# A change to a kernel

A Trainium2 kernel in raw Bass. Each change is traced through the code before it is run; then its result is given, and at the end why.

## The inputs

From the reference program:

~~~python
kernel_name = 'mk_seq_postln_d1_jaxref_r8_0fd8a5'
~~~

The reference program's inputs, by name, type and shape:

~~~text
L0_attn_x: float32 [32, 256, 128]
L0_attn_Ws: float32 [16, 128]
L0_attn_bs: float32 [16]
L0_attn_Wi: float32 [16, 128]
L0_attn_bi: float32 [16]
L0_attn_Wo: float32 [128, 16]
L0_attn_bo: float32 [128]
L0_attn_Wg: float32 [128, 128]
L0_attn_bg: float32 [128]
L0_attn_ln_w: float32 [128]
L0_attn_ln_b: float32 [128]
L0_attn_A: float32 [16, 16]
L0_ffn_gate_w: float32 [8, 128]
L0_ffn_gate_b: float32 [8]
L0_ffn_w1: float32 [8, 128, 176]
L0_ffn_b1: float32 [8, 176]
L0_ffn_w3: float32 [8, 128, 176]
L0_ffn_b3: float32 [8, 176]
L0_ffn_w2: float32 [8, 176, 128]
L0_ffn_b2: float32 [8, 128]
L0_ffn_sw1: float32 [128, 176]
L0_ffn_sb1: float32 [176]
L0_ffn_sw3: float32 [128, 176]
L0_ffn_sb3: float32 [176]
L0_ffn_sw2: float32 [176, 128]
L0_ffn_sb2: float32 [128]
~~~

## The kernel

This version passes the check below. Parts that the changes do not touch are left out, as marked.

~~~python
import concourse.bass as bass
from concourse import mybir
from contextlib import ExitStack
def rnn_gate_moe_block(nc, x, Ws, bs, Wi, bi, Wo, bo, Wg, bg, ln_w, ln_b, A,
                       gate_w, gate_b, w1, b1, w3, b3, w2, b2, sw1, sb1, sw3, sb3, sw2, sb2, out):
    fp32, bf16, int32 = mybir.dt.float32, mybir.dt.bfloat16, mybir.dt.int32
    ALU, ACT, AX = mybir.AluOpType, mybir.ActivationFunctionType, mybir.AxisListType
    B, S, D = x.shape
    N = A.shape[0]
    E, _, H = w1.shape
    P = 128
    STEPS = 16
    TOK = B * STEPS
    Q = TOK // P
    TILES = S // STEPS
# ... lines 16 to 19 left out
    CHUNKS = (16,)
    FIRST = [sum(CHUNKS[:c]) for c in range(len(CHUNKS))]
    LAST = [FIRST[c] + CHUNKS[c] - 1 for c in range(len(CHUNKS))]
    PAGE, HALF = 2 * P, 2
    PAGES = [(2 * TOK * t + E * (PAGE - 1)) // PAGE for t in CHUNKS]
    STRIDE = [TOK * t + PAGE for t in CHUNKS]
    ROW = D + 2
    DEST, GAIN = D, D + 1
    SLOTS_OUT = 2 * TOK * TILES
    W1A, W3A, WB, W2A, W2B, WIDE = 0, P, 2 * P, 3 * P, 4 * P, 5 * P
    BIAS = WB + REST
    REST3 = 64
    ONE, LARGE = 64, 64.0
# ... lines 33 to 39 stand in the diff
                 mid_norm1=25, second=26, x1T=26, x1T_out=27, logits=28, logits_out=28, shared=30),
        15: dict(AT, og=17, ogT=18, x1=18, mid_stats=19, mid_root0=20, mid_root1=20, mid_root2=21, mid_root3=21, mid_norm0=22,
                 mid_norm1=23, second=23, x1T=24, x1T_out=25, logits=26, logits_out=26, shared=28)}
    GROUPS = [(0, 1), (2, 3), (4, 5), (6, 7), (8, 9), (10, 11), (12, 13), (14,), (15,)]
    ROUTE = dict(top=43, tanh=44, exp=47, score=48, best=50, take=52, choose=54, rank=58, place=61, weigh=64, count=64, table=65, scatter=64)
    ROUTE_LATE = {
        13: dict(top=38, tanh=39, exp=40, score=41, best=42, take=43, choose=44, rank=46, place=48, weigh=49, count=49, table=50, scatter=49),
        14: dict(top=34, tanh=34, exp=35, score=36, best=37, take=38, choose=38, rank=39, place=40, weigh=41, count=41, table=42, scatter=41),
        15: dict(top=27, tanh=27, exp=28, score=29, best=30, take=31, choose=31, rank=32, place=32, weigh=33, count=33, table=34, scatter=33)}
# ... lines 49 to 62 stand in the diff
    def event(what, n, after=0):
        found = [k for k in range(TILES) if at(what, k) == n - after]
        return found[0] if found else None
    def group(what, n):
        found = [b for b in range(len(GROUPS)) if routed(what, b) == n]
        return found[0] if found else None
    def group_of(k):
        return next(b for b, tiles in enumerate(GROUPS) if k in tiles)
    def chunk_of(k):
        return max(c for c in range(len(CHUNKS)) if FIRST[c] <= k)
    def closes(b):
        return GROUPS[b][-1] in LAST
    def lay_out_units():
        start = {}
        for k in range(TILES - 1):
# ... lines 78 to 92 stand in the diff
    SHARED_UNIT = {unit[2:4]: u for u, unit in enumerate(UNITS) if unit[1] == "shared"}
    UNIT_OF_PAGE = {unit[2]: u for u, unit in enumerate(UNITS) if unit[1] == "page"}
    BASE_PAGE = [sum(PAGES[:c]) for c in range(len(CHUNKS))]
    HELD = [(at("x1T", k), at("x1T_out", k) + 1) for k in range(TILES)]
# ... lines 97 to 152 left out
                n = max(n, SLOT[UNIT_OF_PAGE[j - NX]]["send"])
            LOAD_AT.append(max(n, LOAD_AT[-1]) if LOAD_AT else n)
    SUM_AT = {}
# ... lines 156 to 162 stand in the diff
    def summed(n, after):
        return SUM_SLOT.get(n - after)
    BEGIN, END = -48, max(SUM_AT.values()) + 14
    def scatters(n):
        found = []
        for b, tiles in enumerate(GROUPS):
# ... lines 169 to 174 left out
    ov = out.rearrange("b (k tq q) d -> k b tq (q d)", tq=STEPS // Q, q=Q)
    with ExitStack() as ctx:
        def sb(name, shape, dt=fp32):
            return ctx.enter_context(nc.sbuf_tensor(name, shape, dt))
        def pb(name, shape=(P, TOK)):
            return ctx.enter_context(nc.psum_tensor(name, list(shape), fp32))
        def sem(name):
            return ctx.enter_context(nc.semaphore(name))
        xs = [nc.dram_tensor(f"xs{c}", (E * STRIDE[c] + PAGE, ROW), fp32).ap() for c in range(len(CHUNKS))]
        ys = nc.dram_tensor("ys", (SLOTS_OUT + PAGE, D), fp32).ap()
        packed = nc.dram_tensor("packed", (E, P, WIDE), fp32).ap()
        ident = sb("ident", [P, P])
# ... lines 187 to 196 left out
        pad = sb("pad", [P, HALF, ROW])
# ... lines 198 to 205 left out
        wsiT, woT, wgT, aT = sb("wsiT", [D, P]), sb("woT", [P, D]), sb("wgT", [D, D]), sb("aT", [P, P])
# ... lines 207 to 212 left out
        xt = [sb(f"xt{i}", [P, Q, D]) for i in range(NT)]
        xn = sb("xn", [P, Q, D])
        xnT = [sb(f"xnT{i}", [D, TOK]) for i in range(2)]
# ... lines 216 to 218 left out
        x1r = [sb(f"x1r{i}", [P, Q, D]) for i in range(2)]
        x1 = sb("x1", [P, NE * 2 * Q, ROW])
        x1T = [[sb(f"x1T{h}_{i}", [D, PAGE]) for i in range(n)] for h, n in enumerate((NS, TILES))]
        yb = [sb(f"yb{k}", [P, Q, D]) for k in range(TILES)]
        NORMS = {"in": 2, "mid": 2, "out": 3}
        stats = {w: [sb(f"stats_{w}{i}", [P, Q, 6]) for i in range(NORMS[w])] for w in NORMS}
        mv = {w: [sb(f"mv_{w}{i}", [P, Q, 2]) for i in range(NORMS[w])] for w in NORMS}
        ve = {w: [sb(f"ve_{w}{i}", [P, Q]) for i in range(NORMS[w])] for w in NORMS}
        rstd = {w: [sb(f"rstd_{w}{i}", [P, Q]) for i in range(NORMS[w])] for w in NORMS}
# ... lines 228 to 246 left out
        page_expert = [sb(f"page_expert{c}", [1, PAGES[c]], int32) for c in range(len(CHUNKS))]
        page_first = [sb(f"page_first{c}", [1, PAGES[c]], int32) for c in range(len(CHUNKS))]
        page_end = [sb(f"page_end{c}", [1, E], int32) for c in range(len(CHUNKS))]
        xp = [sb(f"xp{i}", [P, HALF, ROW]) for i in range(NX)]
        t3a, t3b = [sb(f"t3a{i}", [P, PAGE]) for i in range(2)], [sb(f"t3b{i}", [REST, PAGE]) for i in range(2)]
        z, hid = [sb(f"z{i}", [P, 2 * PAGE]) for i in range(2)], [sb(f"hid{i}", [P, 2 * PAGE]) for i in range(NH)]
# ... lines 253 to 263 stand in the diff
        biases_ready, packed_stored = sem("biases_ready"), sem("packed_stored")
        id_made, const_made, pool_step, consts_ready = sem("id_made"), sem("const_made"), sem("pool_step"), sem("consts_ready")
        setup_dve, setup_tr = sem("setup_dve"), sem("setup_tr")
        state_weights_ready, out_weights_ready = sem("state_weights_ready"), sem("out_weights_ready")
        x_loaded = [sem(f"x_loaded{i}") for i in range(NT)]
        bn_done = {w: sem(f"bn_done_{w}") for w in ("in", "mid", "out")}
        ve_ready = {w: sem(f"ve_ready_{w}") for w in ("in", "mid", "out")}
        mv_ready = {w: sem(f"mv_ready_{w}") for w in ("in", "mid", "out")}
        pool_r, root_step = {w: sem(f"pool_r_{w}") for w in ("in", "out")}, sem("root_step")
        shift_ready = {w: sem(f"shift_ready_{w}") for w in ("in", "mid", "out")}
        normed = {w: sem(f"normed_{w}") for w in ("in", "mid", "out")}
        xnT_ps, xnT_ready, gate_ps, gate_ready = sem("xnT_ps"), sem("xnT_ready"), sem("gate_ps"), sem("gate_ready")
        h_ps, h_ready, ho_ps, og_ready, ogT_ps = sem("h_ps"), sem("h_ready"), sem("ho_ps"), sem("og_ready"), sem("ogT_ps")
        v_ready, second_copied = sem("v_ready"), [sem(f"second_copied{i}") for i in range(NE)]
        half_kept = [sem(f"half_kept{i}") for i in range(NE)]
        x1T_ps, x1T_ready = sem("x1T_ps"), sem("x1T_ready")
        lg_ps, lg_ready, route_step, th_ready = sem("lg_ps"), sem("lg_ready"), sem("route_step"), sem("th_ready")
        held_ready, rank_ps, place_ready, gain_ready = sem("held_ready"), sem("rank_ps"), sem("place_ready"), sem("gain_ready")
        count_ps, table_step, table_ready = sem("count_ps"), sem("table_step"), sem("table_ready")
        dest_made, pad_made, pad_stored = sem("dest_made"), sem("pad_made"), sem("pad_stored")
        xs_scattered = [sem(f"xs_scattered{b}") for b in range(len(GROUPS))]
        xp_loaded, wp_loaded = [sem(f"xp_loaded{i}") for i in range(NX)], [sem(f"wp_loaded{i}") for i in range(NW)]
        xpT_ps, xpT_ready, w3_ps = sem("xpT_ps"), sem("xpT_ready"), sem("w3_ps")
        t3a_ready, t3b_ready = sem("t3a_ready"), sem("t3b_ready")
        za_ready, zb_ready, hid_ready, down_ps = sem("za_ready"), sem("zb_ready"), sem("hid_ready"), sem("down_ps")
# ... lines 289 to 294 stand in the diff
        def wait(eng, s, v):
            if v > 0:
                eng.wait_ge(s, v)
        def step_cols(t):
            tq, q = divmod(t, Q)
            return slice(q * P + tq, (q + 1) * P, STEPS // Q)
# ... lines 301 to 306 stand in the diff
            return x1T[h][k if h else k % NS][:, :]
# ... lines 308 to 314 stand in the diff
        @block.sync
        def _(sp):
            def one_row(v):
                return v.rearrange("(a d) -> a d", a=1)
            def load_x(k):
                if k >= NT:
                    sp.wait_ge(v_ready, k - NT + 1)
                sp.dma_start(xt[k % NT][:, :, :].rearrange("p q d -> p (q d)"), xv[k]).then_inc(x_loaded[k % NT], 16)
            load_x(0)
            for dst, src in ((ws_t, Ws), (wi_t, Wi), (a_t, A), (wg_t, Wg)):
                sp.dma_start(dst[:, :], src).then_inc(state_weights_loaded, 16)
            load_x(1)
            sp.wait_ge(rows_zeroed, 1)
            for dst, src in ((wo_t[:, :], Wo), (gw_t[:, :], gate_w), (woT[N:N + 1, :], one_row(bo))):
                sp.dma_start(dst, src).then_inc(out_weights_loaded, 16)
            load_x(2)
            for r, at, width, src, ssrc in ((0, 0, P, b1[:, 0:P], sb1[0:P]), (1, 0, P, b3[:, 0:P], sb3[0:P]),
                                            (2, 0, REST, b1[:, P:H], sb1[P:H]), (3, REST3, REST, b3[:, P:H], sb3[P:H])):
                sp.dma_start(brow[r * (E + 1):r * (E + 1) + E, at:at + width], src).then_inc(biases_loaded, 16)
                sp.dma_start(brow[r * (E + 1) + E:(r + 1) * (E + 1), at:at + width], one_row(ssrc)).then_inc(biases_loaded, 16)
            sp.dma_start(gb[:, :], gate_b.partition_broadcast(P)).then_inc(gate_b_loaded, 16)
            sp.wait_ge(weights_zeroed, 1)
            for at, width, wsrc, ssrc in ((W1A, P, w1[:, :, 0:P], sw1[:, 0:P]), (W3A, P, w3[:, :, 0:P], sw3[:, 0:P]),
                                          (WB, REST, w1[:, :, P:H], sw1[:, P:H]), (WB + REST3, REST, w3[:, :, P:H], sw3[:, P:H])):
                sp.dma_start(weights[:, E, at:at + width], ssrc).then_inc(weights_loaded, 16)
                sp.dma_start(weights[:, 0:E, at:at + width], wsrc.rearrange("e d h -> d e h")).then_inc(weights_loaded, 16)
            for at, lo, hi in ((W2A, 0, P), (W2B, P, H)):
                sp.dma_start(weights[0:hi - lo, E, at:at + D], sw2[lo:hi, :]).then_inc(weights_loaded, 16)
                sp.dma_start(weights[0:hi - lo, 0:E, at:at + D], w2[:, lo:hi, :].rearrange("e h d -> h e d")).then_inc(weights_loaded, 16)
            sp.dma_start(weights[ONE:ONE + 1, 0:E, W2B:W2B + D], b2.rearrange("(a e) d -> a e d", a=1)).then_inc(weights_loaded, 16)
# ... lines 345 to 351 stand in the diff
            def load_page(j, c):
                i = j - BASE_PAGE[c]
                if i == 0:
                    sp.wait_ge(pad_stored, 16 * (len(CHUNKS) + E * (c + 1)))
                    for b in range(group_of(FIRST[c]), group_of(LAST[c]) + 1):
                        sp.wait_ge(xs_scattered[b], scattered(b))
                if j == 0:
                    sp.wait_ge(packed_stored, 16)
                first = sp.value_load(page_first[c][0:1, i:i + 1], min_val=0, max_val=E * STRIDE[c])
                if j >= NX:
                    sp.wait_ge(y_scattered[j % NY], page_done(j - NX))
                sp.dma_start(xp[j % NX][:, :, :].rearrange("p h f -> p (h f)"),
                             xs[c][bass.ds(first, PAGE), :].rearrange("(p h) f -> p (h f)", h=HALF)).then_inc(xp_loaded[j % NX], 16)
                expert = sp.value_load(page_expert[c][0:1, i:i + 1], min_val=0, max_val=E - 1)
                if j >= NW:
                    sp.wait_ge(down_ps, UNIT_OF_PAGE[j - NW] + 1)
                sp.dma_start(wp[j % NW][:, :], packed[bass.ds(expert, 1)].rearrange("a p f -> (a p) f")).then_inc(wp_loaded[j % NW], 16)
            loads = [(LOAD_AT[j], j, c) for c in range(len(CHUNKS)) for j in range(BASE_PAGE[c], BASE_PAGE[c] + PAGES[c])]
            firsts = {k: c for c, k in enumerate(FIRST)}
            for n in range(BEGIN, END):
# ... lines 372 to 374 left out
                if n == 14:
                    sp.wait_ge(biases_ready, 1)
                    sp.wait_ge(weights_loaded, 16 * 14)
                    sp.dma_start(packed.rearrange("e p f -> p e f"), weights[:, 0:E, :]).then_inc(packed_stored, 16)
                    sp.wait_ge(pad_made, 3)
                    for c in range(len(CHUNKS)):
                        sp.dma_start(xs[c][E * STRIDE[c]:E * STRIDE[c] + PAGE, :].rearrange("(p h) f -> p (h f)", h=HALF),
                                     pad[:, :, :].rearrange("p h f -> p (h f)")).then_inc(pad_stored, 16)
# ... lines 383 to 387 left out
                k = summed(n, -2)
                if k is not None:
                    c = chunk_of(k)
                    if k in firsts:
                        for i in range(NY):
# ... lines 393 to 400 stand in the diff
                    sp.dma_start(x1_rows(k, 1), x1_rows(k, 0)).then_inc(second_copied[k % NE], 16)
                    if k >= APART:
                        sp.dma_start(yb[k][:, HALF:Q, :], x1_rows(k, 0)[:, HALF:Q, :]).then_inc(half_kept[k % NE], 16)
            for i in range(3):
                sp.wait_ge(out_stored[i], 16 * len(range(i, TILES, 3)))
        @block.gpsimd
        def _(g):
            g.memset(ident[:, :], 0.0).then_inc(pool_step, 1)
# ... lines 409 to 413 left out
            def constants():
                g.memset(bz[:, :, E:2 * E], FILLER)
                g.memset(best[:, :, 2:8], FILLER)
                g.memset(pad[:, :, 0:D], 0.0).then_inc(pad_made, 1)
                g.memset(pad[:, :, GAIN:ROW], 0.0).then_inc(pad_made, 1)
                g.iota(pad[:, :, DEST].bitcast(int32), pattern=[[1, HALF]], base=SLOTS_OUT, channel_multiplier=HALF).then_inc(pad_made, 1)
# ... lines 420 to 429 left out
                                base=-1, pattern=[[1, P]], channel_multiplier=-1).then_inc(consts_set, 1)
            def rsqrt(w, turn):
                i = turn % NORMS[w]
# ... lines 433 to 443 stand in the diff
                k = GROUPS[b][t]
                if i == 0:
                    g.wait_ge(gain_ready, b + 1)
# ... lines 447 to 453 left out
            def scatter_out(j):
                g.wait_ge(evacuated, UNIT_OF_PAGE[j] + 1)
# ... lines 456 to 460 left out
            for n in range(BEGIN, END):
# ... lines 462 to 467 left out
                if k is not None:
# ... lines 469 to 472 left out
                    g.iota(dest, pattern=[[1, 2], [2, Q]], base=2 * TOK * k, channel_multiplier=2 * Q).then_inc(dest_made, 1)
                for b, i in scatters(n):
                    scatter_in(b, i)
                for u, j in pages_at("send", n):
                    scatter_out(j)
# ... lines 478 to 486 stand in the diff
            for r, src in enumerate((bg, ln_w, ln_b, bs, bi)):
                act.dma_start(vrow[r:r + 1, 0:src.shape[0]], src.rearrange("(a d) -> a d", a=1)).then_inc(vectors_loaded, 16)
            act.wait_ge(const_made, 1)
            nc.scalar.activation(primer[:, :], neghalf[:, :], ACT.Silu)
            def normalize(w, turn, src, dst, groups):
# ... lines 492 to 501 stand in the diff
                return wp[UNITS[u][2] % NW][base:base + height, BIAS + col:BIAS + col + 1]
            def third_a(u):
                wait(act, za_ready, u - 1)
                act.wait_ge(w3_ps, u + 1)
                nc.scalar.activation(t3a[u % 2][:, :], p3[:, 0:PAGE], ACT.Identity, bias=bias_of(u, 1, P)).then_inc(t3a_ready, 1)
            def third_b(u):
                wait(act, zb_ready, u - 1)
# ... lines 509 to 511 left out
            def silu(u):
                wait(act, down_ps, u - NH + 1)
# ... lines 514 to 516 left out
            for n in range(BEGIN, END):
                if n == AT["xnT_out"]:
                    act.wait_ge(state_weights_ready, 1)
                if 0 <= n < STEPS * TILES:
                    k, t = divmod(n, STEPS)
                    c = step_cols(t)
                    act.wait_ge(h_ps, n + 1)
                    nc.scalar.activation(hT[k % 2][0:N, c], pu[k % 2][0:N, c], ACT.Tanh, bias=bu[:, 0:1]).then_inc(h_ready, 1)
                for q in range(Q):
# ... lines 526 to 532 stand in the diff
                    if k is not None:
                        act.wait_ge(xnT_ps, k + 1)
                        ins = nc.scalar.activation(xnT[k % 2][:, cols], pm[:, cols], ACT.Identity, scale=lnw, bias=lnb)
                        if h:
                            ins.then_inc(xnT_ready, 1)
                    k = event("gate_out", n, h)
                    if k is not None:
                        act.wait_ge(gate_ps, k + 1)
                        wait(act, og_ready, k - NG + 1)
                        ins = nc.scalar.activation(gth[k % NG][:, cols], pm[:, cols], ACT.Tanh, scale=0.5, bias=bgh[:, 0:1])
                        if h:
                            ins.then_inc(gate_ready, 1)
                    k = event("x1T_out", n, h)
                    if k is not None:
                        act.wait_ge(x1T_ps, k + 1)
                        if k >= NS and h == 0:
                            act.wait_ge(lg_ps, k - NS + 1)
                            act.wait_ge(wb_ps, SHARED_UNIT[k - NS, 0] + 1)
# ... lines 551 to 556 stand in the diff
                    j = Q * len(GROUPS[b])
                    nc.scalar.activation(ex8["th"][:, 0:j, :], ex8["ls"][:, 0:j, :], ACT.Tanh, scale=0.125).then_inc(th_ready, 1)
                for u, j in pages_at("xT", n):
# ... lines 560 to 562 left out
                    nc.scalar.activation(xpT[j % NP][:, :], pt[:, 0:PAGE], ACT.Identity).then_inc(xpT_ready, 1)
# ... lines 564 to 570 left out
                for h in range(2):
                    k = summed(n, 7 + h)
                    if k is not None:
# ... lines 574 to 585 stand in the diff
            def link(ins):
                count_of[0] += 1
                ins.then_inc(setup_dve, 1)
                v.wait_ge(setup_dve, count_of[0])
            tt = nc.vector.tensor_tensor
# ... lines 591 to 593 left out
            nc.vector.memset(ones[:, :], 1.0)
            nc.vector.memset(wsiT[:, :], 0.0)
            nc.vector.memset(aT[:, :], 0.0)
# ... lines 597 to 605 stand in the diff
                tt(out=bu[:, :], in0=bsc, in1=bic, op=ALU.add)
                nc.vector.tensor_scalar(out=bgh[:, :], in0=bgc, scalar1=0.5, scalar2=None, op0=ALU.mult)
                nc.vector.tensor_copy(wsiT[:, 0:N], t[:, 0:N])
                nc.vector.tensor_copy(wgT[:, :], t[:, 144:144 + D])
                nc.vector.tensor_copy(aT[0:N, 0:N], t[0:N, 272:272 + N]).then_inc(state_weights_ready, 1)
# ... lines 611 to 627 left out
            def expert_biases():
                v.wait_ge(weights_loaded, 16 * 14)
                v.wait_ge(setup_tr, 3)
                nc.vector.tensor_scalar(out=weights[ONE:ONE + 1, :, W2B:W2B + D], in0=weights[ONE:ONE + 1, :, W2B:W2B + D],
                                        scalar1=1.0 / LARGE, scalar2=None, op0=ALU.mult)
                nc.vector.tensor_copy(weights[:, :, BIAS:BIAS + 4],
                                      ph[:, 0:4 * (E + 1)].rearrange("p (r e) -> p e r", r=4)).then_inc(biases_ready, 1)
            def moments(w, src, turn, parts=(0, 1)):
# ... lines 636 to 642 stand in the diff
                v.wait_ge(bn_done[w], turn + 1)
                for q in range(Q):
                    ins = nc.vector.bn_aggr(out=mv[w][i][:, q, :], in_=stats[w][i][:, q, :])
                ins.then_inc(mv_ready[w], 1)
                v.wait_ge(mv_ready[w], turn + 1)
                if w == "mid":
                    nc.vector.tensor_scalar(out=ve[w][i][:, :], in0=mv[w][i][:, :, 1], scalar1=4 * EPS, scalar2=None,
                                            op0=ALU.add).then_inc(ve_ready[w], 1)
                else:
                    wait(v, pool_r[w], turn - NORMS[w] + 1)
                    nc.vector.tensor_scalar(out=ve[w][i][:, :], in0=mv[w][i][:, :, 1], scalar1=EPS, scalar2=None,
                                            op0=ALU.add).then_inc(ve_ready[w], 1)
            def scale(w, turn):
                i = turn % NORMS[w]
                v.wait_ge(pool_r[w], turn + 1)
                wait(v, normed[w], turn - NORMS[w] + 1)
                nc.vector.scalar_tensor_tensor(out=shift[w][i][:, :], in0=mv[w][i][:, :, 0], scalar=-1.0,
                                               in1=rstd[w][i][:, :], op0=ALU.mult, op1=ALU.mult).then_inc(shift_ready[w], 1)
            def mid_root(k, part):
                y, ve_ = rstd["mid"][k % 2][:, :], ve["mid"][k % 2][:, :]
                if part == 0:
                    v.wait_ge(ve_ready["mid"], k + 1)
                    wait(v, normed["mid"], k - 1)
                    nc.vector.tensor_scalar(out=y.bitcast(int32), in0=ve_.bitcast(int32), scalar1=-0.5, scalar2=GUESS,
                                            op0=ALU.mult, op1=ALU.add).then_inc(root_step, 1)
                else:
                    done = ROOT * k + 3 * part - 2
                    v.wait_ge(root_step, done)
                    nc.vector.scalar_tensor_tensor(out=root_a[:, :], in0=y, scalar=-0.5, in1=y, op0=ALU.mult, op1=ALU.mult).then_inc(root_step, 1)
                    v.wait_ge(root_step, done + 1)
                    tt(out=root_b[:, :], in0=root_a[:, :], in1=ve_, op=ALU.mult).then_inc(root_step, 1)
                    v.wait_ge(root_step, done + 2)
                    nc.vector.scalar_tensor_tensor(out=y, in0=root_b[:, :], scalar=1.5, in1=y, op0=ALU.add, op1=ALU.mult).then_inc(root_step, 1)
# ... lines 676 to 774 left out
            def table(c):
# ... lines 776 to 805 left out
                tt(out=first_f[:, 0:n], in0=first_f[:, 0:n], in1=at_f[:, 0:n], op=ALU.add).then_inc(table_step, 1)
                then(10)
                nc.vector.tensor_scalar(out=page_first[c][:, :], in0=first_f[:, 0:n], scalar1=float(E * STRIDE[c]), scalar2=None,
                                        op0=ALU.min).then_inc(table_ready, 1)
            def packed_of(u):
                return weights[:, E, :] if UNITS[u][1] == "shared" else wp[UNITS[u][2] % NW][:, :]
            def gate_a(u):
                wait(v, hid_ready, u - 1)
                v.wait_ge(t3a_ready, u + 1)
                v.wait_ge(w1_ps, u + 1)
                nc.vector.scalar_tensor_tensor(out=z[u % 2][:, 0:PAGE], in0=p1[:, 0:PAGE], scalar=packed_of(u)[:, BIAS:BIAS + 1],
                                               in1=t3a[u % 2][:, :], op0=ALU.add, op1=ALU.mult).then_inc(za_ready, 1)
            def gate_b(u):
                v.wait_ge(t3b_ready, u + 1)
                nc.vector.scalar_tensor_tensor(out=z[u % 2][0:REST, PAGE:2 * PAGE], in0=ph[0:REST, 0:PAGE],
                                               scalar=packed_of(u)[0:REST, BIAS + 2:BIAS + 3],
                                               in1=t3b[u % 2][:, :], op0=ALU.add, op1=ALU.mult).then_inc(zb_ready, 1)
            def result(u):
                v.wait_ge(down_ps, u + 1)
                y = py[:, 0:PAGE].rearrange("p (h d) -> p h d", h=HALF)
                if UNITS[u][1] == "shared":
                    k, half = UNITS[u][2:4]
                    v.wait_ge(normed["mid"], k + 1)
# ... lines 829 to 834 left out
                    tt(out=yb[k][:, qs, :], in0=y, in1=own, op=ALU.add).then_inc(evacuated, 1)
                else:
                    j = UNITS[u][2]
                    if j >= NY:
                        v.wait_ge(y_scattered[j % NY], page_done(j - NY))
# ... lines 840 to 852 stand in the diff
                if n == -1:
                    other_weights()
                if n == 10:
                    expert_biases()
                k = event("og", n)
                if k is not None:
                    v.wait_ge(ho_ps, k + 1)
                    v.wait_ge(gate_ready, k + 1)
                    nc.vector.scalar_tensor_tensor(out=og[:, :], in0=gth[k % NG][:, :], scalar=1.0, in1=pu[k % 2][:, :],
                                                   op0=ALU.add, op1=ALU.mult).then_inc(og_ready, 1)
                k = event("x1", n)
                if k is not None:
                    v.wait_ge(ogT_ps, k + 1)
                    wait(v, normed["mid"], k - 1)
                    nc.vector.scalar_tensor_tensor(out=x1r[k % 2][:, :, :], in0=xt[k % NT][:, :, :], scalar=4.0,
                                                   in1=pu[k % 2][:, :].rearrange("p (q d) -> p q d", q=Q),
                                                   op0=ALU.mult, op1=ALU.add).then_inc(v_ready, 1)
# ... lines 870 to 876 stand in the diff
                        mid_root(k, part)
                for h in range(2):
                    k = event(f"mid_norm{h}", n)
                    if k is not None:
# ... lines 881 to 890 left out
                        if h:
                            ins.then_inc(normed["mid"], 1)
                k = event("logits_out", n)
                if k is not None:
# ... lines 895 to 897 left out
                    nc.vector.tensor_copy(lg[b % 2][:, t * Q:(t + 1) * Q, :],
                                          pm[:, 0:Q * E].rearrange("p (q e) -> p q e", q=Q)).then_inc(lg_ready, 1)
# ... lines 900 to 905 left out
                if b is not None and closes(b):
# ... lines 907 to 909 left out
                for u in units_at(n, "za", "zb"):
                    if SLOT[u]["za"] == n:
                        gate_a(u)
# ... lines 913 to 933 stand in the diff
        @block.tensor
        def _(pe):
            pe.wait_ge(id_made, 1)
            pe.wait_ge(setup_dve, 3)
            t = p1
            nc.tensor.transpose(t[:, 0:N], wsi_t[:, :], ident[0:N, 0:N])
            nc.tensor.transpose(t[:, 144:144 + D], wg_t[:, :], ident[:, :])
            nc.tensor.transpose(t[0:N, 272:272 + N], a_t[:, :], ident[0:N, 0:N])
            pe.wait_ge(vectors_loaded, 16 * 5)
            nc.tensor.transpose(t[:, 320:352], vrow[:, :], ident[0:32, 0:32]).then_inc(setup_tr, 1)
            def other_weights():
                pe.wait_ge(out_weights_loaded, 16 * 3)
                nc.tensor.transpose(p3[0:N, 16:16 + D], wo_t[:, :], ident[:, :])
                nc.tensor.transpose(p3[:, 288:288 + E], gw_t[:, :], ident[0:E, 0:E]).then_inc(setup_tr, 1)
                pe.wait_ge(biases_loaded, 16 * 8)
                nc.tensor.transpose(ph[:, 0:4 * (E + 1)], brow[:, :], ident[0:4 * (E + 1), 0:4 * (E + 1)]).then_inc(setup_tr, 1)
# ... lines 950 to 976 left out
            def up_w3(u):
                kind, a = UNITS[u][1:3]
                w, src = unit_of(u)
# ... lines 980 to 983 left out
                else:
                    pe.wait_ge(wp_loaded[a % NW], 16 * (a // NW + 1))
                    pe.wait_ge(xpT_ready, a + 1)
                wait(pe, t3a_ready, u)
                nc.tensor.matmul(p3[:, 0:PAGE], w[:, W3A:W3A + P], src, start=True, stop=True).then_inc(w3_ps, 1)
            def up_w1(u):
                w, src = unit_of(u)
                wait(pe, za_ready, u)
                nc.tensor.matmul(p1[:, 0:PAGE], w[:, W1A:W1A + P], src, start=True, stop=True).then_inc(w1_ps, 1)
            def up_rest(u):
                w, src = unit_of(u)
                wait(pe, zb_ready, u)
                nc.tensor.matmul(ph[:, 0:PAGE], w[:, WB:WB + P], src, start=True, stop=True).then_inc(wb_ps, 1)
            def down(u, h):
                w = unit_of(u)[0]
                wait(pe, evacuated, u)
# ... lines 1000 to 1005 left out
            def first_after(what, then, k):
                return sum(at(what, i) < at(then, k) for i in range(TILES))
            def transposer_free(n):
                wait(pe, x1T_ready, sum(at("x1T", k) < n for k in range(TILES)))
                wait(pe, place_ready, sum(routed("rank", b) < n for b in range(len(GROUPS))))
                counts = sum(routed("count", b) < n for b in range(len(GROUPS)) if closes(b))
                wait(pe, table_step, TABLE * (counts - 1) + 1)
                wait(pe, xpT_ready, sum(slot["T"] < n for slot, unit in zip(SLOT, UNITS) if unit[1] == "page"))
# ... lines 1014 to 1024 stand in the diff
                    before = hT[k % 2 if t else 1 - k % 2][:, step_cols((t - 1) % STEPS)]
                    wait(pe, h_ready, n)
                    nc.tensor.matmul(pu[k % 2][:, step_cols(t)], aT[:, :], before, start=False, stop=True,
# ... lines 1028 to 1030 left out
                        down(u, 0)
                    if SLOT[u]["down_too"] == n:
                        down(u, 1)
                k = event("xnT", n)
# ... lines 1035 to 1052 stand in the diff
                if k is not None:
                    nc.tensor.matmul(pu[k % 2][:, PAGE:TOK], wsiT[:, :], xnT[k % 2][:, PAGE:TOK], start=False, stop=True, skip_group_check=True)
                k = event("ho", n)
                if k is not None:
                    pe.wait_ge(h_ready, STEPS * (k + 1))
# ... lines 1058 to 1061 left out
                if k is not None:
                    nc.tensor.matmul(pu[k % 2][:, PAGE:TOK], woT[:, :], hT[k % 2][:, PAGE:TOK], start=True, stop=True).then_inc(ho_ps, 1)
# ... lines 1064 to 1068 left out
                if k is not None:
                    pe.wait_ge(normed["mid"], k + 1)
# ... lines 1071 to 1073 left out
                if k is not None:
                    pe.wait_ge(x1T_ready, k + 1)
                    pe.wait_ge(gate_ready, first_after("gate", "logits", k))
                    wait(pe, lg_ready, k)
# ... lines 1078 to 1086 left out
                if b is not None and closes(b):
                    transposer_free(n)
                    nc.tensor.matmul(pt[:, J * E:J * E + E], ones[:, :], held[b % 2][:, :], start=True, stop=True,
                                     skip_group_check=True).then_inc(count_ps, 1)
                for u, j in pages_at("T", n):
                    pe.wait_ge(xp_loaded[j % NX], 16 * (j // NX + 1))
                    transposer_free(n)
                    wait(pe, xpT_ready, j)
# ... lines 1095 to 1100 stand in the diff
                    if SLOT[u]["w1a"] == n:
                        up_w1(u)
                    if SLOT[u]["wb"] == n:
                        up_rest(u)
# ... lines 1105 to 1122 left out
~~~

## The check

Each version is built for the chip and then run in the instruction-level simulator with its race detector on. The run must end, and the outputs must be finite and agree with the reference within bounds. A version can fail by a data race, a semaphore race, a deadlock, NaN or inf, wrong values, a read of memory that it has not written, or a refusal by the build. The simulator fills memory that was never written with NaN and refuses most reads of bytes that still belong to an earlier tile.

## Change 1, to the kernel above

~~~diff
--- before.py
+++ after.py
@@ -33,7 +33,9 @@
     AT = dict(load=-56, in_stats=-44, in_rstd=-42, in_scale=-34, in_norm=-23, xnT=-19, xnT_out=-17, gate=-14, gate_out=-12, u=-5,
               ho=16, og=19, ogT=21, x1=23, mid_stats=24, mid_root0=25, mid_root1=26, mid_root2=27, mid_root3=28,
               mid_norm0=29, mid_norm1=30, second=31, x1T=31, x1T_out=34, logits=40, logits_out=42, shared=37)
-    AT_LATE = {
+    AT_OWN = {
+        0: dict(AT, xnT=-19, xnT_out=-17, u=-10, gate=0, gate_out=2),
+        1: dict(AT, in_norm=-17, xnT=-12, xnT_out=-11, u=-9, gate=-7, gate_out=-6),
         13: dict(AT, og=18, ogT=19, x1=20, mid_stats=21, mid_root0=22, mid_root1=23, mid_root2=24, mid_root3=25, mid_norm0=26,
                  mid_norm1=27, second=28, x1T=28, x1T_out=29, logits=31, logits_out=32, shared=34),
         14: dict(AT, og=18, ogT=19, x1=20, mid_stats=21, mid_root0=22, mid_root1=22, mid_root2=23, mid_root3=23, mid_norm0=24,
@@ -49,14 +51,14 @@
     PAD_AT, PAGE_AT = 35, 45
     LOOK = 4
     NX, NW, NH, NY, NT, NE, NL, NG, NS, NP, NB = 10, 7, 3, 5, 5, 8, 5, 3, 3, 3, 4
-    APART = 0
+    APART, AFTER = 0, 4
     STAGES = ("T", "xT", "w3a", "w1a", "wb", "t3a", "za", "t3b", "zb", "silu", "down", "down_too", "out", "send")
     SPARSE = dict(zip(STAGES, (0, 0, 1, 2, 4, 2, 4, 8, 9, 12, 21, 25, 29, 30)))
     CLOSING = dict(zip(STAGES, (0, 0, 1, 2, 3, 3, 4, 5, 6, 8, 10, 11, 13, 14)))
     BEHIND = dict(zip(STAGES, (0, 0, 1, 1, 1, 1, 1, 2, 2, 2, 4, 4, 4, 5)))
     DENSE = dict(zip(STAGES, (0, 0, 1, 1, 1, 1, 1, 1, 1, 1, 3, 3, 3, 4)))
     def at(what, k):
-        return STEPS * k + AT_LATE.get(k, AT)[what]
+        return STEPS * k + AT_OWN.get(k, AT)[what]
     def routed(what, b):
         k = GROUPS[b][-1]
         return STEPS * k + ROUTE_LATE.get(k, ROUTE)[what]
@@ -78,15 +80,17 @@
             for g in range(2 if k < APART else 1):
                 start[at("shared", k) + 8 * g] = ("shared", k, g)
         pages_from = STEPS * LAST[-1] + PAGE_AT
-        held_back = [("shared", k, 1) for k in range(APART, TILES)] + [("shared", TILES - 1, 0)]
+        held_back = [("shared", TILES - 1, 0)] + [("shared", k, 1) for k in range(APART, TILES)]
         n = STEPS * TILES
-        for unit in held_back:
+        for unit in held_back[:len(held_back) - AFTER]:
             while n in start:
                 n += 1
             start[n] = unit
             n += 2 if n < routed("weigh", len(GROUPS) - 1) else 1
         for j in range(PAGES[0]):
             start[pages_from + j] = ("page", j, 0)
+        for i, unit in enumerate(held_back[len(held_back) - AFTER:]):
+            start[pages_from + PAGES[0] + i] = unit
         return [(n, *start[n]) for n in sorted(start)]
     UNITS = lay_out_units()
     UNIT_AT = {unit[0]: u for u, unit in enumerate(UNITS)}
@@ -156,7 +160,7 @@
     for c in range(len(CHUNKS)):
         done = SLOT[UNIT_OF_PAGE[BASE_PAGE[c] + PAGES[c] - 1]]["send"] + 4
         for i in range(CHUNKS[c]):
-            SUM_AT[FIRST[c] + i] = done + (4 * i if c + 1 < len(CHUNKS) else 3 * i)
+            SUM_AT[FIRST[c] + i] = done + 3 * i
     SUM_SLOT = {n: k for k, n in SUM_AT.items()}
     SUM_ORDER = sorted(SUM_AT, key=SUM_AT.get)
     TURN = {k: i for i, k in enumerate(SUM_ORDER)}
@@ -253,11 +257,13 @@
         yp = [sb(f"yp{i}", [P, HALF, D]) for i in range(NY)]
         yl = [weights[:, 0:E, :].rearrange("p e f -> p (e f)")[:, i * 2 * TOK:(i + 1) * 2 * TOK].rearrange(
             "p (q c d) -> p q c d", q=Q, c=2) for i in range(NL)]
-        ysum = [sb("ysum", [P, Q, D]), x1r[1]]
+        FOLD = 3
+        ysum = [sb(f"ysum{i}", [P, Q - FOLD, D]) for i in range(2)]
         yo, yn = xt[0:4], [xt[4], xn, x1r[0]]
         pu = [pb(f"pu{i}") for i in range(2)]
         pm = pb("pm")
         pt, p1, p3, ph, py = pb("pt"), pb("p1"), pb("p3"), pb("ph"), pb("py")
+        po = [pu[0], pu[1], pm, pt]
         vectors_loaded, biases_loaded, rows_zeroed = sem("vectors_loaded"), sem("biases_loaded"), sem("rows_zeroed")
         state_weights_loaded, out_weights_loaded = sem("state_weights_loaded"), sem("out_weights_loaded")
         weights_zeroed, weights_loaded, gate_b_loaded = sem("weights_zeroed"), sem("weights_loaded"), sem("gate_b_loaded")
@@ -289,6 +295,7 @@
         w1_ps, wb_ps = sem("w1_ps"), sem("wb_ps")
         evacuated, y_scattered = sem("evacuated"), [sem(f"y_scattered{i}") for i in range(NY)]
         yl_loaded, ysum_ready, yo_ready = [sem(f"yl_loaded{i}") for i in range(NL)], sem("ysum_ready"), sem("yo_ready")
+        po_ps = sem("po_ps")
         out_stored = [sem(f"out_stored{i}") for i in range(3)]
         consts_set = sem("consts_set")
         block = ctx.enter_context(nc.Block())
@@ -301,6 +308,8 @@
         def x1_rows(k, c):
             first = (k % NE) * 2 * Q + c * Q
             return x1[:, first:first + Q, 0:D]
+        def summed_rows(i, q):
+            return po[i % 4][:, q * D:(q + 1) * D] if q < FOLD else yo[i % 4][:, q, :]
         def kept_of(k):
             return len(range(k, APART - 1, -NE))
         def x1T_half(k, h):
@@ -308,7 +317,7 @@
         def scattered(b):
             return 16 * 2 * Q * len(GROUPS[b])
         TABLE, ROOT = 10, 10
-        IDLE = {-19: 24, -14: 8, -5: 8}
+        IDLE = {-19: 12, -10: 4}
         GUESS = float(0x5f3759df)
         def page_done(j):
             return 32 * (j // NY + 1)
@@ -345,7 +354,7 @@
             sp.dma_start(weights[ONE:ONE + 1, E, W2B:W2B + D], one_row(sb2)).then_inc(weights_loaded, 16)
             def pads(c):
                 sp.wait_ge(table_ready, c + 1)
-                for e in range(E):
+                for e in range(0, E, 2):
                     end = sp.value_load(page_end[c][0:1, e:e + 1], min_val=e * STRIDE[c], max_val=e * STRIDE[c] + TOK * CHUNKS[c])
                     sp.dma_start(xs[c][bass.ds(end, PAGE), :].rearrange("(p h) f -> p (h f)", h=HALF),
                                  pad[:, :, :].rearrange("p h f -> p (h f)")).then_inc(pad_stored, 16)
@@ -393,8 +402,14 @@
                             last = max(j for j in range(BASE_PAGE[c] + PAGES[c]) if j % NY == i)
                             sp.wait_ge(y_scattered[i], page_done(last))
                     wait(sp, ysum_ready, TURN[k] - NL + 1)
+                    wait(sp, po_ps, TURN[k] - NL + 1)
                     sp.dma_start(yl[TURN[k] % NL][:, :, :, :].rearrange("p q c d -> p (q c d)"),
                                  ys[2 * TOK * k:2 * TOK * (k + 1), :].rearrange("(p r) d -> p (r d)", p=P)).then_inc(yl_loaded[TURN[k] % NL], 16)
+                k = summed(n, 9)
+                if k is not None:
+                    i = TURN[k]
+                    sp.wait_ge(normed["out"], i + 1)
+                    sp.dma_start(ov[k], yn[i % 3][:, :, :].rearrange("p q d -> p (q d)")).then_inc(out_stored[i % 3], 16)
                 k = event("second", n)
                 if k is not None:
                     sp.wait_ge(normed["mid"], k + 1)
@@ -433,11 +448,6 @@
                 g.wait_ge(ve_ready[w], turn + 1)
                 wait(g, normed[w], turn - NORMS[w] + 1)
                 g.tensor_tensor(out=rstd[w][i][:, :], in0=ve[w][i][:, :], in1=neghalf[:, :], op=ALU.pow).then_inc(pool_r[w], 1)
-            def add_loaded(i):
-                g.wait_ge(yl_loaded[i % NL], 16 * (i // NL + 1))
-                wait(g, yo_ready, i - 1)
-                g.tensor_tensor(out=ysum[i % 2][:, :, :], in0=yl[i % NL][:, :, 0, :], in1=yl[i % NL][:, :, 1, :],
-                                op=ALU.add).then_inc(ysum_ready, 1)
             def scatter_in(b, i):
                 t, rest = divmod(i, 2 * Q)
                 c, q = divmod(rest, Q)
@@ -478,9 +488,6 @@
                 k = summed(n, 4)
                 if k is not None:
                     rsqrt("out", TURN[k])
-                k = summed(n, 0)
-                if k is not None and k >= FIRST[-1]:
-                    add_loaded(TURN[k])
         @block.scalar
         def _(act):
             act.wait_ge(rows_zeroed, 1)
@@ -492,10 +499,16 @@
                 i = turn % NORMS[w]
                 act.wait_ge(shift_ready[w], turn + 1)
                 for q in groups:
-                    ins = nc.scalar.activation(dst[:, q, :], src[:, q, :], ACT.Identity, scale=rstd[w][i][:, q:q + 1],
+                    ins = nc.scalar.activation(dst[:, q, :], src(q), ACT.Identity, scale=rstd[w][i][:, q:q + 1],
                                                bias=shift[w][i][:, q:q + 1])
                 if groups[-1] == Q - 1:
                     ins.then_inc(normed[w], 1)
+            def pads(c):
+                act.wait_ge(table_ready, c + 1)
+                for e in range(1, E, 2):
+                    end = act.value_load(page_end[c][0:1, e:e + 1], min_val=e * STRIDE[c], max_val=e * STRIDE[c] + TOK * CHUNKS[c])
+                    act.dma_start(xs[c][bass.ds(end, PAGE), :].rearrange("(p h) f -> p (h f)", h=HALF),
+                                  pad[:, :, :].rearrange("p h f -> p (h f)")).then_inc(pad_stored, 16)
             def bias_of(u, col, height, base=0):
                 if UNITS[u][1] == "shared":
                     return weights[base:base + height, E, BIAS + col:BIAS + col + 1]
@@ -526,7 +539,7 @@
                     k = event("in_norm", n, q)
                     if k is not None:
                         wait(act, xnT_ps, k)
-                        normalize("in", k, xt[k % NT], xn, (q,))
+                        normalize("in", k, lambda q: xt[k % NT][:, q, :], xn, (q,))
                 for h in range(2):
                     cols = slice(h * PAGE, (h + 1) * PAGE)
                     k = event("xnT_out", n, h)
@@ -551,6 +564,9 @@
                         ins = nc.scalar.activation(x1T_half(k, h), pt[:, cols], ACT.Identity)
                         if h:
                             ins.then_inc(x1T_ready, 1)
+                for c in range(len(CHUNKS)):
+                    if n == STEPS * LAST[c] + PAD_AT:
+                        pads(c)
                 b = group("tanh", n)
                 if b is not None:
                     act.wait_ge(route_step, 22 * b + 2)
@@ -574,12 +590,8 @@
                         i = TURN[k]
                         if h == 0:
                             wait(act, out_stored[i % 3], 16 * (i // 3))
-                        normalize("out", i, yo[i % 4], yn[i % 3], (2 * h, 2 * h + 1))
-                k = summed(n, 9)
-                if k is not None:
-                    i = TURN[k]
-                    act.wait_ge(normed["out"], i + 1)
-                    act.dma_start(ov[k], yn[i % 3][:, :, :].rearrange("p q d -> p (q d)")).then_inc(out_stored[i % 3], 16)
+                        for q in (2 * h, 2 * h + 1):
+                            normalize("out", i, lambda q: summed_rows(i, q), yn[i % 3], (q,))
         @block.vector
         def _(v):
             count_of = [0]
@@ -597,9 +609,10 @@
             nc.vector.memset(hT[0][:, :], 1.0)
             link(nc.vector.memset(hT[1][:, :], 1.0))
             link(nc.vector.memset(hT[1][0:N, step_cols(STEPS - 1)], 0.0))
-            def state_weights():
+            def sum_weights():
                 v.wait_ge(state_weights_loaded, 16 * 4)
                 link(tt(out=wsi_t[:, :], in0=ws_t[:, :], in1=wi_t[:, :], op=ALU.add))
+            def state_weights():
                 v.wait_ge(setup_tr, 1)
                 t = p1
                 link(nc.vector.tensor_copy(vcol[:, :], t[:, 320:352]))
@@ -636,7 +649,7 @@
                 i = turn % NORMS[w]
                 for h in parts:
                     for q in (2 * h, 2 * h + 1):
-                        ins = nc.vector.bn_stats(out=stats[w][i][:, q, :], in_=src[:, q, :])
+                        ins = nc.vector.bn_stats(out=stats[w][i][:, q, :], in_=src(q))
                 if 1 not in parts:
                     return
                 ins.then_inc(bn_done[w], 1)
@@ -840,13 +853,15 @@
                     tt(out=yp[j % NY][:, :, :], in0=y, in1=xp[j % NX][:, :, GAIN].unsqueeze(2).to_broadcast([P, HALF, D]),
                        op=ALU.mult).then_inc(evacuated, 1)
             for n in range(BEGIN, END):
-                if n == -34:
+                if n == -35:
+                    sum_weights()
+                if n == -33:
                     state_weights()
                 for h in range(2):
                     k = event("in_stats", n, h)
                     if k is not None:
                         v.wait_ge(x_loaded[k % NT], 16 * (k // NT + 1))
-                        moments("in", xt[k % NT], k, (h,))
+                        moments("in", lambda q: xt[k % NT][:, q, :], k, (h,))
                 k = event("in_scale", n)
                 if k is not None:
                     scale("in", k)
@@ -870,7 +885,7 @@
                 k = event("mid_stats", n)
                 if k is not None:
                     v.wait_ge(v_ready, k + 1)
-                    moments("mid", x1r[k % 2], k)
+                    moments("mid", lambda q: x1r[k % 2][:, q, :], k)
                 for part in range(4):
                     k = event(f"mid_root{part}", n)
                     if k is not None:
@@ -913,21 +928,24 @@
                     if SLOT[u]["zb"] == n:
                         gate_b(u)
                 k = summed(n, 0)
-                if k is not None and k < FIRST[-1]:
+                if k is not None:
                     i = TURN[k]
                     v.wait_ge(yl_loaded[i % NL], 16 * (i // NL + 1))
                     wait(v, yo_ready, i - 1)
-                    tt(out=ysum[i % 2][:, :, :], in0=yl[i % NL][:, :, 0, :], in1=yl[i % NL][:, :, 1, :], op=ALU.add).then_inc(ysum_ready, 1)
+                    tt(out=ysum[i % 2][:, :, :], in0=yl[i % NL][:, FOLD:Q, 0, :], in1=yl[i % NL][:, FOLD:Q, 1, :],
+                       op=ALU.add).then_inc(ysum_ready, 1)
                 k = summed(n, 2)
                 if k is not None:
                     i = TURN[k]
                     v.wait_ge(ysum_ready, i + 1)
                     wait(v, normed["out"], i - 3)
-                    tt(out=yo[i % 4][:, :, :], in0=ysum[i % 2][:, :, :], in1=yb[k][:, :, :], op=ALU.add).then_inc(yo_ready, 1)
+                    tt(out=yo[i % 4][:, FOLD:Q, :], in0=ysum[i % 2][:, :, :], in1=yb[k][:, FOLD:Q, :], op=ALU.add).then_inc(yo_ready, 1)
                 k = summed(n, 3)
                 if k is not None:
-                    v.wait_ge(yo_ready, TURN[k] + 1)
-                    moments("out", yo[TURN[k] % 4], TURN[k])
+                    i = TURN[k]
+                    v.wait_ge(yo_ready, i + 1)
+                    v.wait_ge(po_ps, i + 1)
+                    moments("out", lambda q: summed_rows(i, q), i)
                 k = summed(n, 6)
                 if k is not None:
                     scale("out", TURN[k])
@@ -1014,11 +1032,24 @@
             def hold_clock(times):
                 for _ in range(times):
                     nc.tensor.matmul(py[:, 0:PAGE], ones[:, :], ones[:, :].unsqueeze(1).to_broadcast([P, HALF, P]), start=True, stop=True)
+            def last_sum(k):
+                i = TURN[k]
+                if i == 0:
+                    pe.wait_ge(v_ready, TILES)
+                    pe.wait_ge(lg_ready, TILES)
+                    pe.wait_ge(xpT_ready, PAGES[0])
+                pe.wait_ge(yl_loaded[i % NL], 16 * (i // NL + 1))
+                pe.wait_ge(evacuated, max(SHARED_UNIT[k, h] for h in range(HALF)) + 1)
+                wait(pe, normed["out"], i - 3)
+                bank = po[i % 4][:, 0:FOLD * D].rearrange("p (q d) -> p q d", q=FOLD)
+                nc.tensor.matmul(bank, ident[:, :], yl[i % NL][:, 0:FOLD, 0, :], start=True, stop=False)
+                nc.tensor.matmul(bank, ident[:, :], yl[i % NL][:, 0:FOLD, 1, :], start=False, stop=False)
+                nc.tensor.matmul(bank, ident[:, :], yb[k][:, 0:FOLD, :], start=False, stop=True).then_inc(po_ps, 1)
             first_down = SLOT[0]["down"]
             for n in range(BEGIN, END):
                 if n < first_down:
                     hold_clock(IDLE.get(n, 0) if n < 0 else 2 if n < 16 else 1)
-                if n == -2:
+                if n == 1:
                     other_weights()
                 if 0 <= n < STEPS * TILES:
                     k, t = divmod(n, STEPS)
@@ -1035,18 +1066,20 @@
                 if k is not None:
                     pe.wait_ge(normed["in"], k + 1)
                     wait(pe, lg_ready, first_after("logits", "xnT", k))
+                    wait(pe, gate_ready, first_after("gate", "xnT", k))
                     four_transposes(pm, lambda q: xn[:, q, :], xnT_ps)
                 k = event("gate", n)
+                if k is not None:
+                    pe.wait_ge(xnT_ready, k + 1)
+                    nc.tensor.matmul(pm[:, 0:PAGE], wgT[:, :], xnT[k % 2][:, 0:PAGE], start=True, stop=True)
+                k = event("gate", n, 1)
+                if k is not None:
+                    nc.tensor.matmul(pm[:, PAGE:TOK], wgT[:, :], xnT[k % 2][:, PAGE:TOK], start=True, stop=True).then_inc(gate_ps, 1)
+                k = event("u", n)
                 if k is not None:
                     pe.wait_ge(xnT_ready, k + 1)
                     if k == 0:
                         pe.wait_ge(state_weights_ready, 1)
-                    nc.tensor.matmul(pm[:, 0:PAGE], wgT[:, :], xnT[k % 2][:, 0:PAGE], start=True, stop=True)
-                k = event("gate", n, 1)
-                if k is not None:
-                    nc.tensor.matmul(pm[:, PAGE:TOK], wgT[:, :], xnT[k % 2][:, PAGE:TOK], start=True, stop=True).then_inc(gate_ps, 1)
-                k = event("u", n)
-                if k is not None:
                     wait(pe, v_ready, k - 1)
                     nc.tensor.matmul(pu[k % 2][:, 0:PAGE], wsiT[:, :], xnT[k % 2][:, 0:PAGE], start=True, stop=True, skip_group_check=True)
                 k = event("u", n, 1)
@@ -1095,6 +1128,9 @@
                     for h in range(HALF):
                         ins = nc.tensor.transpose(pt[:, h * P:(h + 1) * P], xp[j % NX][:, h, 0:D], ident[:, :])
                     ins.then_inc(xpT_ps, 1)
+                k = summed(n, 1)
+                if k is not None:
+                    last_sum(k)
                 for u in units_at(n, "w3a", "w1a", "wb"):
                     if SLOT[u]["w3a"] == n:
                         up_w3(u)
~~~

### Trace

1. Hunks in order.
 - Schedule: `AT_OWN` adds tiles 0 and 1 (xnT, gate, u, in_norm slots; pm, pu, xnT).
 - `AFTER = 4`; `held_back` reordered, its last four units placed behind the pages.
 - `SUM_AT` spacing stays 3.
 - `FOLD = 3`: two `ysum` tiles of [P, 1, D]; `po` aliases pu0, pu1, pm, pt; new semaphore `po_ps`; `summed_rows`.
 - `IDLE` changes (py only).
 - `pads` is split between SP (even experts) and ACT (odd experts), both on `pad_stored`.
 - Output stores move from ACT to SP; `yl` loads also wait on `po_ps`.
 - Pool loses `add_loaded`; Vector adds row group 3 only; PE adds groups 0..2 in `last_sum`.
 - `normalize` and `moments` take callables.
 - `sum_weights` is split from `state_weights`; PE `other_weights` moves to n = 1; the gate/u waits are rearranged.

2. Tile 0 and 1 schedule, bank pm. xnT(0) is at -19, its copy at -17/-16; u(0) at -10; gate(0) at 0/1, gate_out at 2/3; xnT(1) at 4, copy at 5/6; u(1) at 7/8; gate(1) at 9/10, copy at 10/11; xnT(2) at 13. Can xnT(1) overwrite gate(0)? The added `wait(pe, gate_ready, first_after("gate", "xnT", k))` gives 1 for k = 1 and 2 for k = 2. ACT raises gate_ready to 1 in slot 3, which needs only h_ps 4 from PE slot 3. That is ordered and has no cycle. xnT[0] is rewritten only after xnT_ps 3, which PE issues after gate(0) and u(0).

3. State weights. u(0) at -10 now comes before gate(0) at 0, and the `state_weights_ready` wait moved with it, so wsiT and wgT are covered. PE waits `setup_dve` 3: the two linked memsets plus the add in `sum_weights` at -35 make 3. `state_weights` at -33 waits `setup_tr` 1, which PE raises at its head.

4. PE `other_weights` at 1, Vector `other_weights` at -1. Does PE before slot 1 need Vector work after -1? PE slot 0 needs xnT_ready 1. ACT slots -1..2 run in_norm(1), needing shift_ready 2 from Vector in_scale(1) at 16-34 = -18. No cycle appears.

5. Pads on ACT. ACT waits only `table_ready`, yet reads `pad`, which Pool made. Who orders pad_made? SP waits `pad_made` 3 at n = 14 and later issues load_x(5), scheduled at 80-56 = 24. Vector waits its x_loaded before in_stats(5), long before `table` at 274. The chain closes. Expert regions are disjoint: end ≤ e*STRIDE + TOK*16 and PAGE more rows stay within the stride. The one waiter takes the full 16*(1+E), so mixing two issuers on `pad_stored` leaves no partial count.

6. Final sum. The split (2h, 2h+1) gives Q = 4, TOK = 512, D = 128. The PE output is 3*128 = 384 fp32, inside one 2 KiB bank. The operands are `ident` and [P,3,128] views in SBUF. The flags run start, neither, stop, one group per bank, which matches the PSUM page of the Trainium skill on the first matmul of a group. The first trip, i = 0, waits v_ready 16, lg_ready 16 and xpT_ready PAGES[0], covering the readers of pu, pm and pt. For i = 4 the wait is normed["out"] 1, meaning tile 0 is finished by ACT. Vector waits po_ps i+1 before bn_stats; ACT waits shift_ready, which follows it. No two engines meet in one bank.

7. yl reuse: load i waits ysum_ready i-4 and po_ps i-4, so both readers of tile i-5 are done. Stores on SP: store i sits at SUM+9, behind load i+3 at SUM+7, which needs only ysum_ready and po_ps of i-1. ACT at SUM+7 waits for store i-3, at SP slot SUM. No cycle. `normalize` increments only at q = 3, once per tile.

8. Shared units behind the pages. The last four are (12,1)..(15,1). x1T[1] has one tile per k, and the weights used are `weights[:, E, :]`, outside the yl view 0:E. `last_sum(12)` waits `evacuated` past max(SHARED_UNIT). Vector's own yb read follows ysum_ready of a later Vector instruction. The sums of tiles 12..15 start at done+36 or later, after those results if the slots follow the starts.

9. The other end of `held_back`. It is now [(15,0), (0,1), ..., (15,1)], 17 units, and the first 13 are placed from n = 256. Is 256 free? The ordinary starts cover k = 0..14, the last at 16*14+30 = 254. So start[256] = ("shared", 15, 0), then (0,1) at 258, up to (11,1) at 277. Before the change (15,0) was last: nine units at 256..272 by twos, then 274..281, so it stood at 281.

10. When does x1T of tile 15 exist? `AT_OWN[15]` gives x1T=24, so PE transposes at 264; x1T_out=25, so ACT copies at 265/266. Every printed stage table puts `w3a` at start+1, so PE meets up_w3 of (15,0) at 257, and `w1a` by 258. Its source is `x1T_half(15, 0)`. The wait for the shared kind is among left-out lines 980 to 983; the natural one is x1T_ready 16, since the printed page branch waits on its own operand's readiness. PE is one in-order stream: standing at 257 for x1T_ready 16, it never issues the transposes at 264 that raise x1T_ps to 16. ACT at 265 waits `x1T_ps` 16. The recurrence is stopped too: PE's h matmuls end at 255, so tile 15's ho at 240+16 = 256 and ogT at 258 include work behind the stop. That is a cycle.

11. Can something move the unit later? SLOT is computed in left-out lines 97 to 152. Monotone stages would not move it: the unit before it starts at 254. `HELD`, the pairs (x1T, x1T_out+1), may feed that code, but its use is not printed. `at("shared", 15)` = 268 is not consulted by the printed layout for this unit.

12. Weighing. The pm schedule, pads, the final sum and the store move all close. The remaining fault is the placement of (15,0) at 256, eight slots before its input is transposed on the same engine. If the slots follow the printed offsets, it stops on every schedule, at PE waiting for x1T_ready. Only a delay in unseen slot code would save it. The forecast is a deadlock.

Verdict before the run: it deadlocks (chance of passing: 32 in 100).

### Result

The version passed the check.

## Why change 1 passed

A near version deadlocked:

~~~text
DeadlockException: Deadlock detected!
simulate(): machine quiescent with 47 timeline(s) still parked — deadlock:
  core 0 I-2456: parked on SemWait { wait: SyncWait { sync_type: semaphore, id: 126, ant_name: Some("ve_ready_in"), wait_mode: sem_ge_imm, wait_value: Some(5), wait_reg: None }, receive_overhead_ns: 8 }
  core 0 I-3561: parked on SemWait { wait: SyncWait { sync_type: semaphore, id: 145, ant_name: Some("h_ps"), wait_mode: sem_ge_imm, wait_value: Some(15), wait_reg: None }, receive_overhead_ns: 8 }
[cut]
~~~

From that version to this one:

~~~diff
--- before.py
+++ after.py
@@ -36,5 +36,5 @@
     AT_OWN = {
         0: dict(AT, xnT=-19, xnT_out=-17, u=-10, gate=0, gate_out=2),
-        1: dict(AT, in_norm=-16, xnT=-12, xnT_out=-10, u=-7, gate=-5, gate_out=-3),
+        1: dict(AT, in_norm=-17, xnT=-12, xnT_out=-11, u=-9, gate=-7, gate_out=-6),
         13: dict(AT, og=18, ogT=19, x1=20, mid_stats=21, mid_root0=22, mid_root1=23, mid_root2=24, mid_root3=25, mid_norm0=26,
                  mid_norm1=27, second=28, x1T=28, x1T_out=29, logits=31, logits_out=32, shared=34),
~~~

The tight place is bank `pm` at tile 2's transpose. PE slot 13 is `xnT(2)` (32-19), and there `wait(pe, gate_ready, first_after("gate", "xnT", k))` asks for 2, because both gates are in earlier slots. ACT raises `gate_ready` to 2 in the second half of `gate_out(1)`, but in each slot ACT first executes `act.wait_ge(h_ps, n + 1)`.

In this version `gate=-7, gate_out=-6` puts the gate at slots 9 and 10 and its copy at 10 and 11. ACT then needs `h_ps` 12, which PE's slot 11 supplies before slot 13. `xnT_out=-11` and `u=-9` make room for this.

In the near version `gate=-5, gate_out=-3` puts the copy at 13 and 14. PE stops in slot 13, having supplied only `h_ps` 14. ACT in slot 14 waits for 15 before it can raise `gate_ready` to 2. I-3561 is parked on exactly `h_ps` 15. The PE partner is likely the `gate_ready` wait, since the message is cut. The `ve_ready_in` 5 wait of I-2456, from `rsqrt` for turn 4, is likely a consequence.

The rule comes from the code: both engines run their slots in order, so a cross-engine wait must be met by a slot that, like the slots ahead of it on its engine, needs nothing from behind the waiting instruction.

On a chip. No chip run of this version is shown, and a pass in the simulator leaves that open.

The trace in hindsight. Steps 10 to 12 went wrong. Step 10 took `start[256]` plus the offset table as the real issue slot of `up_w3` for (15,0), and called a shared-unit wait "natural". Step 11 said "Monotone stages would not move it". The printed PE loop issues from `SLOT[u]["w3a"]`, not from `start`, so the stop at 257 was never established. The pass refutes the predicted stop; how `SLOT` avoids it is not shown.

Step 10 is also false on ho(15): it is issued at 256 and 257, ahead of the unit loop in the same slot, so it would not lie behind the stop. Nor would the recurrence be stopped, as step 10 says: its matmuls end at 255, before 257. Of the recurrence, ho(15) and ogT(15), only ogT(15) at 258 would lie behind.

Step 2 had the decisive wait and its value 2 for k = 2, but followed the ACT side only for `gate_ready` 1. The printed slots show the rest: copy at 11, `h_ps` 12, PE slot 11 before 13. The layout counts of step 9 (256, 277, 281) and the waits of steps 3 and 5 to 7 hold on recount.

To carry over. When slot offsets of a software-pipelined kernel move, recompute for each counted wait the slot of the engine that meets it, and check that this engine's own per-slot wait is supplied by work issued ahead of the waiting instruction. A start table is not an issue slot where the code issues from another table.
